# A change to a kernel

A Trainium2 kernel in raw Bass. Each change is traced through the code before it is run; then its result is given, and at the end why.

## The inputs

From the reference program:

~~~python
kernel_name = 'mk_hybrid_d1_jaxref_r4_18c4ee'
~~~

The reference program's inputs, by name, type and shape:

~~~text
L0_attn_a_x: float32 [16, 512, 256]
L0_attn_a_Wq: float32 [256, 256]
L0_attn_a_Wk: float32 [256, 256]
L0_attn_a_Wv: float32 [256, 256]
L0_attn_a_Wo: float32 [256, 256]
L0_attn_b_Wq: float32 [256, 256]
L0_attn_b_bq: float32 [256]
L0_attn_b_Wk: float32 [256, 256]
L0_attn_b_bk: float32 [256]
L0_attn_b_Wv: float32 [256, 256]
L0_attn_b_bv: float32 [256]
L0_attn_b_Wf: float32 [16, 256]
L0_attn_b_bf: float32 [16]
L0_attn_b_Wo: float32 [256, 256]
L0_attn_b_bo: float32 [256]
L0_ffn_router_w: float32 [64, 256]
L0_ffn_w_gate: float32 [64, 256, 192]
L0_ffn_w_up: float32 [64, 256, 192]
L0_ffn_w_down: float32 [64, 192, 256]
L0_ffn_ws_gate_up: float32 [256, 384]
L0_ffn_ws_down: float32 [192, 256]
~~~

## The kernel

This version passes the check below. Parts that the changes do not touch are left out, as marked.

~~~python
import math
import numpy as np
def wait(eng, sem, value):
    if not isinstance(value, int) or value > 0:
        eng.wait_ge(sem, value)
def passed_by(eng, passed):
    eng.sem_inc(passed, 1)
def walk(eng, total, trip, look_back, stages):
    deepest = max(lag for lag, _ in stages)
    lead = trip * -(-(deepest + look_back) // trip)
    def step(s, k, peeled):
        for lag, stage in stages:
# ... lines 13 to 21 left out
def turns(n, k, trip):
    return n // trip if isinstance(n, int) else (n - k) // trip
# ... lines 24 to 35 left out
def attention_project(nc, dram, x_in, wq, wk, wv, const, ahead):
# ... lines 37 to 44 left out
    S = TPB * P
# ... lines 46 to 48 left out
    with ExitStack() as ctx:
# ... lines 50 to 94 left out
        def _(sp):
# ... lines 96 to 98 left out
            def load(n, k):
# ... lines 100 to 102 left out
                if isinstance(n, int) and n == 1:
# ... lines 104 to 117 left out
            def load_first(n, k):
                if isinstance(n, int) and n in (5, 7):
# ... lines 120 to 153 left out
        def _(dve):
# ... lines 155 to 168 left out
            def rotate(n, k):
                j, u = k % TPB, k % 2
                if j == 0 and isinstance(n, int) and n == 0:
# ... lines 172 to 191 left out
        def _(act):
# ... lines 193 to 201 left out
            def evacuate_x(n, k):
# ... lines 203 to 206 left out
                if isinstance(n, int) and n < len(ahead) / 2:
                    for held, source in ahead[2 * n:2 * n + 2]:
                        act.dma_start(held, source).then_inc(ahead_loaded, 16)
            def evacuate_v(n, k):
                j, u = k % TPB, k % 2
                act.wait_ge(v_projected, n + 1)
                if j == 0:
                    wait(act, v_stored[k // TPB], 16 * turns(n, k, TRIP))
                nc.scalar.activation(v[:, k // TPB, j, :], ps_v[u][:], ACT.Copy).then_inc(v_copied, 1)
            def high(n, k):
                j, u = k % TPB, k % 2
                act.wait_ge(qk_turned, n + 1)
                if j == 0:
                    wait(act, parts_stored[k // TPB], 16 * turns(n, k, TRIP))
                nc.scalar.activation(parts[:, k // TPB, 0, :, j * P:(j + 1) * P], ps_t[u][:], ACT.Copy).then_inc(high_done, 1)
            def middle(n, k):
                j, u = k % TPB, k % 2
                act.wait_ge(rest_done, n + 1)
                nc.scalar.activation(parts[:, k // TPB, 1, :, j * P:(j + 1) * P], rest[:, u, :].rearrange("p (g t) -> p g t", g=4), ACT.Copy,
                                     scale=REST_SCALE).then_inc(mid_done, 1)
            walk(act, TILES, TRIP, TRIP, [(1, normalise), (7, middle), (2, evacuate_x), (3, evacuate_v), (5, high)])
            act.wait_ge(ahead_loaded, 16 * len(ahead))
        @block.tensor
        def _(pe):
            pe.wait_ge(ident_in, 16)
            for i in range(6):
                if i % 2 == 0:
                    pe.wait_ge(w_in[i // 2], 16)
                wait(pe, w_copied, i - 1)
                for c in range(2):
                    last = nc.tensor.transpose(ps_t[i % 2][:, c, :], w_rows[:, i, c * P:(c + 1) * P], ident[:])
                last.then_inc(w_turned, 1)
            pe.wait_ge(w_copied, 6)
            def turn_x(n, k):
                j, u = k % TPB, k % 2
                pe.wait_ge(xn_done, n + 1)
                wait(pe, xnT_done, n)
                for c in range(2):
                    last = nc.tensor.transpose(ps_x[:, c, :], xn[:, j, c * P:(c + 1) * P], ident[:])
                last.then_inc(x_turned, 1)
            def project(n, k):
                j, u = k % TPB, k % 2
                pe.wait_ge(xnT_done, n + 1)
                wait(pe, rot_done, n - 1)
                for c in range(2):
                    last = nc.tensor.matmul(ps_qk[u][:], xnT[:, u, c, :], w_qk[:, c, :], start=c == 0, stop=c == 1)
                last.then_inc(qk_projected, 1)
                wait(pe, v_copied, n - 1)
                for c in range(2):
                    last = nc.tensor.matmul(ps_v[u][:], xnT[:, u, c, :], w_v[:, c, :], start=c == 0, stop=c == 1)
                last.then_inc(v_projected, 1)
            def turn_qk(n, k):
                j, u = k % TPB, k % 2
                pe.wait_ge(qk_done, n + 1)
                wait(pe, rest_done, n - 1)
                for g in range(4):
                    last = nc.tensor.transpose(ps_t[u][:, g, :], qk[:, u, g * P:(g + 1) * P], ident[:])
                last.then_inc(qk_turned, 1)
            walk(pe, TILES, TRIP, TRIP, [(2, turn_x), (3, project), (5, turn_qk)])
def attention_mix(nc, dram, x_in, x_out, const):
    import concourse.bass as bass
    from concourse import mybir
    from contextlib import ExitStack
    fp32, fp16 = mybir.dt.float32, mybir.dt.float16
    ALU, ACT, AX = mybir.AluOpType, mybir.ActivationFunctionType, mybir.AxisListType
    P, D, H, DK, S = 128, 256, 16, 16, 512
    SEQS, QT = 16, S // P
    PAIRS = H // 2
    PERIOD = 2 * PAIRS
    TOTAL = SEQS * PAIRS
    HALF = H // 2
    VW = 2 * DK
    PART_ROWS, SHIFT_ROWS = SLOTS * DK, 2
    FILL_ROW = 32
    L_TURN, L_S, L_MIX, L_OCOPY, L_OTURN = 1, 6, 8, 9, 11
    L_ATT, L_OUT = (11, 13), (12, 14)
    def turns_in_order(order, total):
        at, n = {}, 0
        for s in range(total):
            for name, lag, every, phase in order:
                if 0 <= s - lag < TOTAL and (s - lag) % every == phase:
# ... lines 288 to 294 stand in the diff
    M_AT, S_AT = turns_in_order(M_ORDER, TOTAL + 16), turns_in_order(S_ORDER, TOTAL + 16)
    M_PERIOD, S_PERIOD = 2 * (8 * PAIRS + PAIRS // 2), 2 * (8 * PAIRS + 2 + 2 + 2)
    with ExitStack() as ctx:
        def sb(name, shape, dt=fp32):
            return ctx.enter_context(nc.sbuf_tensor("a2_" + name, shape, dt))
        def pb(name, shape, dt=fp32):
            return ctx.enter_context(nc.psum_tensor("a2_" + name, shape, dt))
        def sem(name):
            return nc.alloc_semaphore("a2_" + name)
        woT = sb("woT", [P, 2, D])
        fill = sb("fill", [P, 1])
        ident, wo_rows = const["ident_sb"], const["wo_rows"]
        qs = [const["first_qs"], const["second"][:, 0:PAIRS * S].rearrange("p (g t) -> p g t", g=PAIRS)]
        ks = [const["first_ks"], const["second"][:, PAIRS * S:2 * PAIRS * S].rearrange("p (g t) -> p g t", g=PAIRS)]
        vs = sb("vs", [P, QT, D])
        va = [sb(f"va{u}", [P, QT, H * VW]) for u in range(2)]
        xr = [sb(f"xr{u}", [P, QT, D]) for u in range(2)]
        row_max = sb("row_max", [P, 2, QT, 2, 4])
        high = sb("high", [P, QT, 2, 4], fp16)
        high_low = sb("high_low", [P, QT, 2, 2, 4])
        m_parts = sb("m_parts", [2 * HALF, 2, S], fp16)
        probs = sb("probs", [P, 2, 4, QT, S])
        o_sb = sb("o_sb", [P, 2, S])
        rden = sb("rden", [P, 2, QT, 4])
        att = sb("att", [P, 2, QT, D])
        attT = sb("attT", [P, 2, 4, P])
        xo = sb("xo", [P, 2, 2, D])
        ps_m = [pb(f"ps_m{u}", [P, S]) for u in range(M_RING)]
        ps_s = [pb(f"ps_s{u}", [P, S]) for u in range(S_RING)]
        ps_o = pb("ps_o", [P, S])
        w_turned, w_copied, fill_set = sem("w_turned"), sem("w_copied"), sem("fill_set")
        rows_set = sem("rows_set")
        va_zeroed, va_ones = sem("va_zeroed"), sem("va_ones")
        first_loaded = [[sem(f"first_loaded{u}{f}") for f in range(2)] for u in range(2)]
        v_loaded, va_done, pool_passed = sem("v_loaded"), sem("va_done"), sem("pool_passed")
        xr_loaded = [sem(f"xr_loaded{u}") for u in range(2)]
        m_even_loaded, m_odd_loaded = ([sem(f"m_{e}_loaded{f}") for f in range(2)] for e in ("even", "odd"))
        m_filled, m_drained, s_filled, s_drained = sem("m_filled"), sem("m_drained"), sem("s_filled"), sem("s_drained")
        high_set, high_wide, low_set = sem("high_set"), sem("high_wide"), sem("low_set")
        pv_done, o_copied, rden_done, added = sem("pv_done"), sem("o_copied"), sem("rden_done"), sem("added")
        stored = const["x1_stored"]
        block = ctx.enter_context(nc.Block(no_gpsimd_drain=True))
        class Pair:
            def __init__(self, base, k):
                self.base, self.k = base, k
                self.p, self.u = k % PAIRS, k // PAIRS % 2
            def count(self, per_pair, extra):
                return self.base * PERIOD * per_pair + self.k * per_pair + extra
            def ahead(self, pairs):
                return Pair(self.base, self.k + pairs)
        def turn_of(table, per_period, name, step):
            if isinstance(step.base, int):
                return table.get((name, PERIOD * step.base + step.k), -1)
            first = table[name, PERIOD + step.k]
            assert table[name, TOTAL - 2 * PERIOD + step.k] - first == (TOTAL // PERIOD - 3) * per_period
            return step.base * per_period + (first - per_period)
        def m_turn(name, step):
# ... lines 352 to 366 stand in the diff
                for lag, stage in stages:
                    if peeled and not 0 <= PERIOD * base + k - lag < TOTAL:
                        continue
                    stage(Pair(base, k - lag), Pair(base, k))
            for base in range(unrolled):
                for k in range(PERIOD):
                    step(base, k, True)
            with eng.Fori(unrolled, TOTAL // PERIOD) as base:
                for k in range(PERIOD):
                    step(base, k, False)
            for k in range(deepest):
                step(TOTAL // PERIOD, k, True)
        @block.sync
        def _(sp):
            def load_qk(b, u, f):
                for to, source in operands(dram["parts"], qs[u], ks[u], b, f):
                    sp.dma_start(to, source).then_inc(first_loaded[u][f], 16)
            def scores_read(seq, f):
                wait(sp, s_filled, s_turn("score7", seq.ahead(4 * f + 3 + L_S)) + 1)
            def load_m(seq, u, f):
                wait(sp, s_drained, s_turn("shift", seq.ahead(4 * f + 3 + L_TURN)) + 1)
                for r in range(2):
                    row, at = PART_ROWS + r, r * 4
                    sp.dma_start(qs[u][row:row + 1, f * 4:(f + 1) * 4, :], m_parts[at:at + 4, f, :]).then_inc(m_even_loaded[f], 16)
            def sequence(seq, b, u, last):
                before = seq.ahead(-PAIRS)
                first = isinstance(b, int) and b == 0
                if first:
                    load_m(seq, u, 0)
                if not last:
                    scores_read(before, 0)
                    if first:
                        sp.wait_ge(rows_set, 2)
                    load_qk(b + 1, 1 - u, 0)
                if not first:
                    load_m(seq, u, 0)
                wait(sp, va_done, b)
                sp.dma_start(vs[:], x_rows(dram["v"], b)).then_inc(v_loaded, 16)
                if not last:
                    scores_read(before, 1)
                    load_qk(b + 1, 1 - u, 1)
                load_m(seq, u, 1)
                wait(sp, added, seq.base * 4 + 2 * u - 2)
                sp.dma_start(xr[u][:], x_rows(x_in, b)).then_inc(xr_loaded[u], 16)
            def x_rows(t, b):
                return t[bass.ds(b * S, S), :].rearrange("(t p) d -> p t d", p=P)
            for u in range(2):
                sp.wait_ge(const["parts_stored"][u], 16 * SEQS // 2)
            for b in range(4):
                sequence(Pair(b // 2, b % 2 * PAIRS), b, b % 2, False)
            with sp.Fori(2, SEQS // 2 - 1) as i:
                for u in range(2):
                    sequence(Pair(i, u * PAIRS), 2 * i + u, u, False)
            for b in (SEQS - 2, SEQS - 1):
                sequence(Pair(b // 2, b % 2 * PAIRS), b, b % 2, b == SEQS - 1)
            for q in range(2):
                sp.wait_ge(stored[q], 16)
            sp.dma_start(const["ahead_x"][:].rearrange("p (t d) -> p t d", d=D), x_rows(x_out, 0)).then_inc(const["ahead_loaded"], 16)
        @block.gpsimd
        def _(pool):
            def heads_of(u):
                return va[u][:].rearrange("p t (h w) -> p t h w", w=VW)
            nc.gpsimd.memset(fill[:], -1.0).then_inc(fill_set, 1)
            pool.wait_ge(fill_set, 1)
            for u in range(2):
                nc.gpsimd.memset(va[u][:], 0.0).then_inc(va_zeroed, 1)
            pool.wait_ge(va_zeroed, 2)
            for u in range(2):
                nc.gpsimd.memset(heads_of(u)[:, :, :, DK:DK + 1], 1.0).then_inc(va_ones, 1)
            pool.wait_ge(va_ones, 2)
            def split(n, step):
                if n.k % 4 != 3:
                    return
                group = n.k // 4
                pool.wait_ge(m_drained, m_turn("max7", n) + 1)
                passed_by(pool, pool_passed)
                nc.gpsimd.tensor_copy(high[:], row_max[:, group % 2]).then_inc(high_set, 1)
                pool.wait_ge(high_set, quarter(n))
                passed_by(pool, pool_passed)
                nc.gpsimd.tensor_copy(high_low[:, :, :, 0, :], high[:]).then_inc(high_wide, 1)
                pool.wait_ge(high_wide, quarter(n))
                nc.gpsimd.tensor_tensor(high_low[:, :, :, 1, :], row_max[:, group % 2], high_low[:, :, :, 0, :], ALU.subtract).then_inc(low_set, 1)
            def load_odd(n, step):
                if n.k % 4 != 3:
                    return
                f = n.p // 4
                pool.wait_ge(s_drained, s_turn("shift", step) + 1)
                passed_by(pool, pool_passed)
                for r in range(2):
                    row, at = EDGE + PART_ROWS + r, HALF + r * 4
                    pool.dma_start(qs[n.u][row:row + 1, f * 4:(f + 1) * 4, :], m_parts[at:at + 4, f, :]).then_inc(m_odd_loaded[f], 16)
            def spread(n, step):
                if n.p != 0:
                    return
                pool.wait_ge(v_loaded, eighth(n, 16))
                wait(pool, pv_done, n.count(2, -2 * PAIRS))
                passed_by(pool, pool_passed)
                for t in range(QT):
                    last = nc.gpsimd.tensor_copy(heads_of(n.u)[:, t, :, 0:DK], vs[:, t, :].rearrange("p (h d) -> p h d", d=DK))
                last.then_inc(va_done, 1)
            def quarter(n):
                return n.base * (PERIOD // 4) + n.k // 4 + 1
            def eighth(n, per):
                return n.base * (PERIOD // PAIRS * per) + (n.k // PAIRS + 1) * per
            def residual(q):
                def stage(n, step):
                    if n.p != PAIRS - 1:
                        return
                    pool.wait_ge(s_drained, s_turn(f"out{q}", n.ahead(L_OUT[q])) + 1)
                    if q == 0:
                        pool.wait_ge(xr_loaded[n.u], n.base * 16 + n.k // PERIOD * 16 + 16)
                    passed_by(pool, pool_passed)
                    nc.gpsimd.tensor_tensor(xo[:, q], xo[:, q], xr[n.u][:, 2 * q:2 * q + 2, :], ALU.add).then_inc(added, 1)
                return stage
            def store(q):
                def stage(n, step):
                    if n.p != PAIRS - 1:
                        return
                    pool.wait_ge(added, eighth(n, 2) - 1 + q)
                    row = n.base * (2 * S) + (n.k // PAIRS) * S + q * 2 * P
                    pool.dma_start(x_out[bass.ds(row, 2 * P), :].rearrange("(t p) d -> p t d", p=P), xo[:, q]).then_inc(stored[q], 16)
                return stage
            walk_pairs(pool, [(L_TURN, split), (L_TURN, load_odd), (L_S, spread), (L_OUT[0] + 1, residual(0)), (L_OUT[0] + 1, store(0)),
                              (L_OUT[1] + 1, residual(1)), (L_OUT[1] + 1, store(1))])
        @block.tensor
        def _(pe):
            for c in range(2):
                for i in range(2):
                    last = nc.tensor.transpose(ps_s[0][:, (2 * c + i) * P:(2 * c + i + 1) * P], wo_rows[:, i, c * P:(c + 1) * P], ident[:])
            last.then_inc(w_turned, 1)
            def max_products(t):
                def stage(n, step):
                    u = n.u
# ... lines 500 to 506 stand in the diff
                                         start=True, stop=True).then_inc(m_filled, 1)
                return stage
            def turn_shift(n, step):
                if n.p % 4 != 3:
                    return
                pe.wait_ge(w_copied, 1)
                pe.wait_ge(low_set, n.base * (PERIOD // 4) + n.k // 4 + 1)
                wait(pe, s_drained, s_free("shift", step))
                bank = s_bank("shift", step)
                for t in range(QT):
                    last = nc.tensor.transpose(bank[0:2 * HALF, t * P:(t + 1) * P], high_low[:, t].rearrange("p e r g -> p (e r g)"), ident[:])
                last.then_inc(s_filled, 1)
            def scores(t):
                def stage(n, step):
                    u = n.u
                    if n.p % 4 == 0 and t == 0:
                        f = n.p // 4
                        pe.wait_ge(m_even_loaded[f], n.base * 64 + n.k // PAIRS * 32 + 32)
                        pe.wait_ge(m_odd_loaded[f], n.base * 64 + n.k // PAIRS * 32 + 32)
                    names = [f"score{2 * t + e}" for e in range(2)]
                    wait(pe, s_drained, s_free(names[1], step))
                    for e in range(2):
                        rows = slice(EDGE * e, EDGE * e + PART_ROWS + SHIFT_ROWS)
                        nc.tensor.matmul(s_bank(names[e], step)[:], ks[u][rows, n.p, t * P:(t + 1) * P], qs[u][rows, n.p, :],
                                         start=True, stop=True).then_inc(s_filled, 1)
                return stage
            def mix_values(second):
                def stage(n, step):
                    t = 2 * (n.k % 2) + second
                    group = n.k // 2
                    if t == 0:
                        pe.wait_ge(s_drained, s_turn("score7", n.ahead(1 + L_S)) + 1)
                        wait(pe, o_copied, n.base * (PERIOD // 2) + group)
                        if n.p == 0:
                            pe.wait_ge(va_done, n.base * 2 + n.k // PAIRS + 1)
                    h0 = 4 * (n.p // 2)
                    for j in range(4):
                        last = nc.tensor.matmul(ps_o[VW * j:VW * (j + 1), :], va[n.u][:, t, (h0 + j) * VW:(h0 + j + 1) * VW],
                                                probs[:, group % 2, j, t, :], start=t == 0, stop=t == QT - 1)
                    last.then_inc(pv_done, 1)
                return stage
            def turn_output(n, step):
                if n.p % 2 != 1:
# ... lines 550 to 556 stand in the diff
                last.then_inc(m_filled, 1)
            def turn_att(q):
                def stage(n, step):
                    if n.p != PAIRS - 1:
                        return
                    pe.wait_ge(m_drained, m_turn("output", n.ahead(L_OTURN)) + 1)
                    wait(pe, s_drained, s_free(f"att{q}", step))
                    bank = s_bank(f"att{q}", step)
                    for t in range(2):
                        for c in range(2):
                            at = (2 * t + c) * P
                            last = nc.tensor.transpose(bank[:, at:at + P], att[:, n.u, 2 * q + t, c * P:(c + 1) * P], ident[:])
                    last.then_inc(s_filled, 1)
                return stage
            def project(q):
                def stage(n, step):
                    if n.p != PAIRS - 1:
                        return
                    pe.wait_ge(s_drained, s_turn(f"att{q}", n.ahead(L_ATT[q])) + 1)
                    wait(pe, s_drained, s_free(f"out{q}", step))
                    bank = s_bank(f"out{q}", step)
                    for t in range(2):
                        for c in range(2):
# ... lines 580 to 588 stand in the diff
            def maxima(t):
                def stage(n, step):
                    for e in range(2):
                        name = f"max{2 * t + e}"
                        dve.wait_ge(m_filled, m_turn(name, step) + 1)
                        nc.vector.tensor_reduce(row_max[:, n.k // 4 % 2, t, e, n.p % 4:n.p % 4 + 1], m_bank(name, step)[:], AX.X, ALU.max).then_inc(m_drained, 1)
                return stage
            def normalise(n, step):
                if n.p % 2 != 1:
                    return
                group = n.k // 2
                dve.wait_ge(m_filled, m_turn("output", step) + 1)
                heads = m_bank("output", step)[:].rearrange("p (t j w) -> p t j w", t=QT, w=VW)
                nc.vector.reciprocal(rden[:, group % 2], heads[:, :, :, DK]).then_inc(rden_done, 1)
                dve.wait_ge(rden_done, n.base * (PERIOD // 2) + group + 1)
                h0 = 4 * (n.p // 2)
                dst = att[:, n.u, :, h0 * DK:(h0 + 4) * DK].rearrange("p t (j d) -> p t j d", d=DK)
                over = rden[:, group % 2].rearrange("p t (j o) -> p t j o", o=1).to_broadcast([P, QT, 4, DK])
                nc.vector.tensor_tensor(dst, heads[:, :, :, 0:DK], over, ALU.mult).then_inc(m_drained, 1)
            walk_pairs(dve, [(0, maxima(0)), (0, maxima(1)), (L_OTURN, normalise), (0, maxima(2)), (0, maxima(3))], unrolled=2)
        @block.scalar
        def _(act):
            act.wait_ge(w_turned, 1)
            nc.scalar.activation(woT[:], ps_s[0][:].rearrange("p (c a) -> p c a", c=2), ACT.Copy).then_inc(w_copied, 1)
            act.wait_ge(fill_set, 1)
            for k in range(2):
                act.wait_ge(const["parts_stored"][k], 16 * SEQS // 2)
            for e in range(2):
                at = slice(EDGE * e + FILL_ROW, EDGE * (e + 1))
                source = fill[at, :].rearrange("p (g t) -> p g t", g=1).to_broadcast([EDGE - FILL_ROW, PAIRS, S])
                nc.scalar.activation(ks[1][at, :, :], source, ACT.Copy).then_inc(rows_set, 1)
            def exponentials(i):
                def stage(n, step):
                    group, j, t = n.k // 2, 2 * (n.k % 2) + i % 2, i // 2
                    if j == 0:
                        wait(act, pv_done, n.count(2, t + 1 - 2 * QT))
                    name = f"score{i}"
                    act.wait_ge(s_filled, s_turn(name, step) + 1)
                    nc.scalar.activation(probs[:, group % 2, j, t, :], s_bank(name, step)[:], ACT.Exp, scale=DK ** -0.5).then_inc(s_drained, 1)
                return stage
            def copy_shift(n, step):
                if n.p % 4 != 3:
                    return
                f = n.p // 4
                act.wait_ge(s_filled, s_turn("shift", step) + 1)
                wait(act, m_even_loaded[f], n.base * 64 + n.k // PAIRS * 32)
                wait(act, m_odd_loaded[f], n.base * 64 + n.k // PAIRS * 32)
                nc.scalar.activation(m_parts[:, f, :], s_bank("shift", step)[0:2 * HALF, :], ACT.Copy).then_inc(s_drained, 1)
            def copy_output(n, step):
                if n.p % 2 != 1:
                    return
                group = n.k // 2
                act.wait_ge(pv_done, n.count(2, 2))
                wait(act, m_filled, m_turn("output", n.ahead(L_OTURN - 4)) + 1)
                nc.scalar.activation(o_sb[:, group % 2, :], ps_o[:], ACT.Copy).then_inc(o_copied, 1)
            def copy_att(q):
                def stage(n, step):
                    if n.p != PAIRS - 1:
                        return
                    act.wait_ge(s_filled, s_turn(f"att{q}", step) + 1)
                    nc.scalar.activation(attT[:, q], s_bank(f"att{q}", step)[:].rearrange("p (a b) -> p a b", b=P), ACT.Copy).then_inc(s_drained, 1)
                return stage
            def copy_out(q):
                def stage(n, step):
                    if n.p != PAIRS - 1:
                        return
                    act.wait_ge(s_filled, s_turn(f"out{q}", step) + 1)
                    wait(act, stored[q], n.base * 32 + n.k // PAIRS * 16)
                    nc.scalar.activation(xo[:, q], s_bank(f"out{q}", step)[:].rearrange("p (t d) -> p t d", d=D), ACT.Copy).then_inc(s_drained, 1)
                return stage
            walk_pairs(act, [(L_OCOPY, copy_output)] + [(L_S, exponentials(i)) for i in range(4)] + [(L_TURN, copy_shift)]
                       + [(L_S, exponentials(i)) for i in range(4, 8)] + [(L_ATT[0], copy_att(0)), (L_ATT[1], copy_att(1))]
                       + [(L_OUT[0], copy_out(0)), (L_OUT[1], copy_out(1))])
def moe_front(nc, tag, dram, x_in, x_out, const):
    from concourse import mybir
    from contextlib import ExitStack
    fp32, bf16 = mybir.dt.float32, mybir.dt.bfloat16
    ALU, ACT, AX = mybir.AluOpType, mybir.ActivationFunctionType, mybir.AxisListType
    P, D, T, E, SF, CAP = 128, 256, 8192, 64, 192, 128
    SR = SF - P
    TILES, TPR = T // P, 4
    ROUNDS, S = TILES // TPR, TPR * P
# ... lines 671 to 677 left out
    L_NORM, L_LOGITS, L_GATE = 1, 2, 3
# ... lines 679 to 1078 left out
def moe_experts(nc, tag, dram, x_out, const):
# ... lines 1080 to 1085 left out
    PAIRS, C = E // 2, 2
# ... lines 1087 to 1091 left out
    L_SAME, L_TURN, L_GU, L_TURN_H, L_DOWN, L_SCATTER = 2, 3, 4, 5, 6, 7
# ... lines 1093 to 1347 left out
def forget_attention(nc, x_in, x_out, const):
# ... lines 1349 to 1359 left out
    ROWS, HALVES, PAIR = 4, 2, 2
    HOLD = 18
    RAMP = 8
    L_NORM, L_TURN, L_VF, L_LOGS, L_FEED, L_PHI, L_UPTO, L_EXPAND, L_S, L_PV, L_OUT, L_ADD = 1, 2, 3, 4, 6, 7, 8, 10, 11, 12, 13, 14
    def place(h):
        return h % 8 // PAIR * 4 + h // 8 * PAIR + h % PAIR
    with ExitStack() as ctx:
# ... lines 1367 to 1409 left out
        ps_s = [pb(f"ps_s{u}", [P, HALVES, PAIR * P]) for u in range(ROWS)]
# ... lines 1411 to 1478 left out
        def _(dve):
# ... lines 1480 to 1517 left out
            def weigh(r):
                def stage(n):
# ... lines 1520 to 1524 left out
                    nc.vector.tensor_tensor(weight[:, n % 2, heads, :], ps_s[r][:].rearrange("p h (j t) -> p (h j) t", t=P),
# ... lines 1526 to 1539 left out
            in_turn([(L_ADD, all_but_last(add)), (L_ADD - 1, only_last(add)), (0, statistics), (0, aggregate), (L_NORM, normalise), (L_PHI, features),
                     (L_S, weigh(0)), (L_S, weigh(1)), (L_S, weigh(2)), (L_OUT, all_but_last(invert)), (L_OUT, all_but_last(divide)),
                     (L_OUT - 1, only_last(invert)), (L_OUT - 1, only_last(divide)), (L_S, weigh(3)), (L_VF, negative_gates), (L_LOGS, gate_logs)])
# ... lines 1543 to 1597 left out
        def _(pe):
# ... lines 1599 to 1637 left out
            def scores(n):
                sg, g = n // SG, n % SG
                pe.wait_ge(phi_done, SG * (sg + 1))
                wait(pe, weight_done, ROWS * n)
                for half in range(HALVES):
                    for r in range(ROWS):
                        rows = slice(32 * r, 32 * r + 32)
                        last = nc.tensor.matmul(ps_s[r][:, half, :], kT[rows, sg % 2, half, g * P:(g + 1) * P],
                                                q_bd[rows, sg % 2, half, g, :, :].rearrange("p j t -> p (j t)"), start=True, stop=True)
                last.then_inc(s_ready, 1)
            def mix_values(n):
                pe.wait_ge(weight_done, ROWS * (n + 1))
                wait(pe, o_copied, n)
                for i in range(4):
                    for j in range(4):
                        h = 4 * i + j
                        last = nc.tensor.matmul(ps_o[VW * j:VW * (j + 1), i, :], v_aug[:, n % VB, h, :], weight[:, n % 2, place(h), :], start=True, stop=True)
                last.then_inc(o_ready, 1)
# ... lines 1656 to 1677 left out
            in_turn([(L_TURN - 1, turn_early), (L_VF, project_values), (L_S, scores), (L_PV, mix_values), (L_TURN, turn_x), (L_OUT, all_but_last(turn_output)), (L_OUT - 1, only_last(turn_output)),
# ... lines 1679 to 1725 left out
def program(nc, a):
# ... lines 1727 to 1729 left out
    P, D, T, E, SEQS, S = 128, 256, 8192, 64, 16, 512
# ... lines 1731 to 1756 left out
    with nc.cleanup_on_exit(), ExitStack() as ctx:
# ... lines 1758 to 1763 left out
        with (nc.sbuf_tensor("first_qs", [P, 8, S], fp16) as first_qs, nc.sbuf_tensor("first_ks", [P, 8, S], fp16) as first_ks,
              nc.sbuf_tensor("second", [P, 2 * 24 * S], fp16) as second):
# ... lines 1766 to 1777 left out
def constants():
    P, S, DK, T = 128, 512, 16, 8192
# ... lines 1780 to 1784 left out
    step, col = p // 8, p % 8
# ... lines 1786 to 1814 left out
~~~

## The check

Each version is built for the chip and then run in the instruction-level simulator with its race detector on. The run must end, and the outputs must be finite and agree with the reference within bounds. A version can fail by a data race, a semaphore race, a deadlock, NaN or inf, wrong values, a read of memory that it has not written, or a refusal by the build. The simulator fills memory that was never written with NaN and refuses most reads of bytes that still belong to an earlier tile. The race detector takes semaphore waits and drains, with what follows from them, as order. Queue order serves between TensorE's matmuls and transposes, except in the row-tile case below; on another engine it does not order a compute instruction's write after an earlier compute instruction's read, whatever the distance. It also counts as data races, when nothing orders them, two engines on one PSUM bank and 32-partition quadrant, reads included; two matmuls from different row tiles of one tiling mode into one bank and quadrant; and two Pool instructions in which different Q7 cores both read or both write the same 16 partitions, the cores being counted from each operand's start partition. A wait on an engine's compute instruction covers its earlier compute instructions. Most reads of SBUF or PSUM bytes last written under another tensor's name are refused, padding included.

## Change 1, to the kernel above

~~~diff
--- before.py
+++ after.py
@@ -288,7 +288,7 @@
                     at[name, s] = n
                     n += 1
         return at
-    M_RING, S_RING = 4, 3
+    M_RING, S_RING = 3, 4
     M_ORDER = [(f"max{i}", 0, 1, 0) for i in range(4)] + [("output", L_OTURN, 2, 1)] + [(f"max{i}", 0, 1, 0) for i in range(4, 8)]
     S_ORDER = ([(f"score{i}", L_S, 1, 0) for i in range(4)] + [("shift", L_TURN, 4, 3)] + [(f"score{i}", L_S, 1, 0) for i in range(4, 8)]
                + [(f"att{q}", L_ATT[q], PAIRS, PAIRS - 1) for q in range(2)] + [(f"out{q}", L_OUT[q], PAIRS, PAIRS - 1) for q in range(2)])
@@ -352,15 +352,17 @@
             return turn_of(M_AT, M_PERIOD, name, step)
         def s_turn(name, step):
             return turn_of(S_AT, S_PERIOD, name, step)
+        def m_place(name, step):
+            return M_AT[name, PERIOD * step.base + step.k if isinstance(step.base, int) else PERIOD + step.k] % M_PERIOD
         def m_bank(name, step):
+            return ps_m[m_place(name, step) % M_RING]
+        def m_free(name, step):
+            return m_turn(name, step) + 1 - (M_RING if m_place(name, step) >= M_PERIOD % M_RING else M_PERIOD % M_RING)
+        def s_bank(name, step):
             s = step.k if not isinstance(step.base, int) else PERIOD * step.base + step.k
-            return ps_m[M_AT[name, s if isinstance(step.base, int) else PERIOD + s] % M_RING]
-        def s_place(name, step):
-            return S_AT[name, PERIOD * step.base + step.k if isinstance(step.base, int) else PERIOD + step.k] % S_PERIOD
-        def s_bank(name, step):
-            return ps_s[s_place(name, step) % S_RING]
+            return ps_s[S_AT[name, s if isinstance(step.base, int) else PERIOD + s] % S_RING]
         def s_free(name, step):
-            return s_turn(name, step) + 1 - (S_RING if s_place(name, step) >= S_PERIOD % S_RING else S_PERIOD % S_RING)
+            return s_turn(name, step) + 1 - S_RING
         def walk_pairs(eng, stages, unrolled=1):
             deepest = max(lag for lag, _ in stages)
             def step(base, k, peeled):
@@ -500,7 +502,7 @@
                     if n.p % 4 == 0 and t == 0:
                         wait(pe, first_loaded[u][n.p // 4], 16 * 4 * SLOTS * (n.base + u))
                     names = [f"max{2 * t + e}" for e in range(2)]
-                    wait(pe, m_drained, m_turn(names[1], step) + 1 - M_RING)
+                    wait(pe, m_drained, m_free(names[0] if m_place(names[0], step) < M_PERIOD % M_RING else names[1], step))
                     for e in range(2):
                         rows = slice(EDGE * e, EDGE * e + PART_ROWS)
                         nc.tensor.matmul(m_bank(names[e], step)[:], qs[u][rows, n.p, t * P:(t + 1) * P], ks[u][rows, n.p, :],
@@ -550,7 +552,7 @@
                     return
                 group = n.k // 2
                 pe.wait_ge(o_copied, n.base * (PERIOD // 2) + group + 1)
-                wait(pe, m_drained, m_turn("output", step) + 1 - M_RING)
+                wait(pe, m_drained, m_free("output", step))
                 bank = m_bank("output", step)
                 for t in range(QT):
                     last = nc.tensor.transpose(bank[:, t * P:(t + 1) * P], o_sb[:, group % 2, t * P:(t + 1) * P], ident[:])
@@ -580,9 +582,9 @@
                             last = nc.tensor.matmul(bank[:, t * D:(t + 1) * D], attT[:, q, 2 * t + c, :], woT[:, c, :], start=c == 0, stop=c == 1)
                     last.then_inc(s_filled, 1)
                 return stage
-            walk_pairs(pe, [(L_MIX + 1, mix_values(1)), (L_S, scores(0)), (0, max_products(0)), (0, max_products(1)), (L_S, scores(1)),
+            walk_pairs(pe, [(L_MIX + 1, mix_values(1)), (0, max_products(0)), (L_S, scores(0)), (L_S, scores(1)), (0, max_products(1)),
                             (L_OTURN, turn_output), (L_MIX, mix_values(0)), (L_TURN, turn_shift),
-                            (L_S, scores(2)), (0, max_products(2)), (0, max_products(3)), (L_S, scores(3)),
+                            (0, max_products(2)), (L_S, scores(2)), (L_S, scores(3)), (0, max_products(3)),
                             (L_ATT[0], turn_att(0)), (L_ATT[1], turn_att(1)), (L_OUT[0], project(0)), (L_OUT[1], project(1))])
         @block.vector
         def _(dve):
~~~

### Trace

1. The hunks, in order.
- Rings: `M_RING, S_RING = 3, 4`, so `ps_m` has three banks and `ps_s` has four.
- Helpers: `m_place`, a new `m_bank` and `m_free` give the M ring the wrap at the period. `s_bank` and `s_free` become the plain modulo form, and `s_place` is removed.
- `max_products`: the wait on `m_drained` takes `m_free` of `names[0]` or of `names[1]`, chosen by place.
- `turn_output`: the wait on `m_drained` uses `m_free("output", step)`.
- PE walk list: `max_products` and `scores` change places within each half of a step. The queue touched is TensorE's, and the semaphores are `m_filled`, `s_filled`, `m_drained` and `s_drained`.

2. Space. `ps_m`, `ps_s` and `ps_o` are [128, 512] fp32, one 2 KiB bank each. The sum was 4+3+1 = 8 and is now 3+4+1 = 8. The Trainium skill's page on PSUM gives eight banks per partition, so they fit.

3. Does anything still call the removed `s_place`? The printed callers use `s_turn`, `s_bank` and `s_free` only. `s_place` was used inside the old `s_bank` and `s_free`, and both are rewritten.

4. The S ring. `S_PERIOD = 2 * (64 + 2 + 2 + 2)` = 140, and 140 % 4 = 0. A turn n therefore always has bank n % 4, also in the loop, where the table's second period stands for the later ones. The previous holder of the bank is turn n-4, and `s_turn + 1 - 4` = n-3 drains covers turns 0..n-4.
For `scores(t)` the wait is for `names[1]`, at turn n+1: n-2 drains, which covers turn n-3, the holder before n+1, and turn n-4, the holder before n. Both turns of the pair are outside that count, so the S side is consistent.

5. Order of S issue in PE: scores(0), scores(1), shift, scores(2), scores(3), att, out. `S_ORDER` is score0-3, shift, score4-7, att, out, so it matches. For M, PE issues max0-1, max2-3, output, max4-5, max6-7, which is `M_ORDER`. DVE's list is maxima(0), maxima(1), normalise, maxima(2), maxima(3), in the same order. Counting drains by turn is valid.

6. Bank reuse on the M ring. `M_PERIOD = 2 * (8 * 8 + 8 // 2)` = 136, and 136 % 3 = 1. The bank is place % 3 with place = turn % 136.
- Place 135 is bank 0 and the next turn, place 0, is also bank 0, one turn apart.
- Place 1 (bank 1) follows place 133, four turns apart. Place 2 follows place 134, also four apart.
- `m_free` returns turn + 1 - 1 = turn for place 0 and turn - 2 for every other place.
As a rule for when a bank is free, this is right. Place 0 must have all earlier turns drained, its immediate predecessor included.

7. Does that requirement fit the pairs? `max_products(t)` waits once, before `for e in range(2)`, and then issues both products. If `names[0]` has place 0 at turn n, the wait is for n drains, and turns 0..n-1 were all issued earlier. If `names[1]` has place 0 at turn n+1, the wait is for n+1 drains, which includes turn n, a product of this same stage that stands after the wait. So the question is which name lands on place 0.

8. Running `turns_in_order` by hand. Each step gives eight max turns. `("output", L_OTURN, 2, 1)` with `L_OTURN` = 11 adds one where s-11 ≥ 0 and (s-11) % 2 = 1, that is s = 12, 14, 16, and so on.
- s = 0..11: 12 × 8 = 96 turns, numbered 0..95.
- s = 12: nine turns, 96..104.
- s = 13: eight, 105..112.
- s = 14: nine, 113..121.
- s = 15: eight, 122..129.
- s = 16: max0..max3 = 130..133, output = 134, max4 = 135, max5 = 136, max6 = 137, max7 = 138.
So turn 136, place 0, is `max5`, which is `names[1]` of `max_products(2)`.

9. The wait at that stage. `walk_pairs(pe, ...)` has `unrolled=1`, so s = 16 is the first trip of `Fori(1, 8)` at k = 0. `m_place("max4")` = `M_AT["max4", 16] % 136` = 135, which is not below 136 % 3 = 1, so the conditional picks `names[1]`. `m_turn("max5")` = base × 136 + (136 - 136) = base × 136. `m_place("max5")` = 0, so `m_free` = base × 136 + 1 - 1 = base × 136. At base 1, PE waits for `m_drained` ≥ 136.

10. Who can raise `m_drained` to 136? Its increments are in `maxima` and `normalise`, one per turn. The 136th is the drain of turn 135, `max4` of s = 16. DVE does `dve.wait_ge(m_filled, m_turn(name, step) + 1)` = 136 before that `tensor_reduce`.
`m_filled` is raised only in `max_products` and `turn_output`. By then PE has issued turns 0..134, so `m_filled` stops at 135. The 136th increment belongs to the `max4` matmul, which stands behind PE's own wait in PE's stream. PE waits for DVE and DVE waits for PE.

11. Could an earlier place 0 stop it sooner, or a different count avoid it? Turn 0 is `max0` of s = 0, place 0, where `m_free` = 0 and `wait` skips a value of 0. `names[0]` is chosen there, and that is harmless. No other turn before 136 has place 0. The initial period is six turns short of 136, and this shift is what places the wrap on `max5`. The assertion in `turn_of` holds: s = 96 against s = 16 differs by 5 × 136, and (8 - 3) × 136 is the same.

12. The remaining places, briefly. `turn_output` at s = 16 is turn 134, so it waits for 132 drains, turns 0..131, all issued before it: no stall. Its place is never 0 in the steady pattern, since outputs at k = 0, 2, ..., 14 have places 134, 15, 32, and so on. The first shift, S turn 0, reuses `ps_s[0]`, where the weights were turned; `pe.wait_ge(w_copied, 1)` closes that.

13. Weighing. The bank arithmetic separates accesses correctly, so no data race comes from the wrap. The single wait ahead of the pair demands a drain of its own first product, at s = 16 in `max_products(2)`. The values there are fixed by the table, so the stop occurs on every schedule and before any output is complete. The forecast is a deadlock between the TensorE and VectorE streams.

Verdict before the run: it deadlocks (chance of passing: 3 in 100).

### Result

The version deadlocked.

~~~text
DeadlockException: Deadlock detected!
simulate(): machine quiescent with 22 timeline(s) still parked — deadlock:
  core 0 I-1949: parked on SemWait { wait: SyncWait { sync_type: semaphore, id: 138, ant_name: Some("a2_s_filled"), wait_mode: sem_ge_imm, wait_value: Some(100), wait_reg: None }, receive_overhead_ns: 0 }
  core 0 I-2468: parked on SemWait { wait: SyncWait { sync_type: semaphore, id: 137, ant_name: Some("a2_m_drained"), wait_mode: sem_ge_reg, wait_value: None, wait_reg: Some("Pool_tmp_2465") }, receive_overhead_ns: 8 }
  core 0 I-3138: parked on SemWait { wait: SyncWait { sync_type: semaphore, id: 137, ant_name: Some("a2_m_drained"), wait_mode: sem_ge_reg, wait_value: None, wait_reg: Some("PE_tmp_3079") }, receive_overhead_ns: 29 }
  core 0 I-4611: parked on SemWait { wait: SyncWait { sync_type: semaphore, id: 136, ant_name: Some("a2_m_filled"), wait_mode: sem_ge_imm, wait_value: Some(136), wait_reg: None }, receive_overhead_ns: 7 }
[cut]
~~~

## Trying a fix

Steps 7 to 10 found this fault. I-4611 is VectorE parked on a2_m_filled for 136, max4's product; I-3138 is TensorE on a2_m_drained through PE_tmp_3079, likely also 136. Each product needs its own m_free wait immediately before it.

~~~diff
--- before.py
+++ after.py
@@ -503,6 +503,6 @@
                         wait(pe, first_loaded[u][n.p // 4], 16 * 4 * SLOTS * (n.base + u))
                     names = [f"max{2 * t + e}" for e in range(2)]
-                    wait(pe, m_drained, m_free(names[0] if m_place(names[0], step) < M_PERIOD % M_RING else names[1], step))
                     for e in range(2):
+                        wait(pe, m_drained, m_free(names[e], step))
                         rows = slice(EDGE * e, EDGE * e + PART_ROWS)
                         nc.tensor.matmul(m_bank(names[e], step)[:], qs[u][rows, n.p, t * P:(t + 1) * P], ks[u][rows, n.p, :],
~~~

With max4 issued before the wait of max5, VectorE can supply drain 136. Every other place waits for turn - 2 drains, all of earlier products, and the last holder of its bank is covered. The tail ends at place 135, so no further wrap occurs. The S ring keeps its order and divides its period. What remains is a hidden fault in the moved stages or left-out lines, and the extra register waits; both look small. Chance of passing: 90 in 100.

The patched version passed the check.

The pass confirms that a wait before each product ends the stop and that the wrapped M ring runs with no race reported; the patched version was not run on a chip. The patch cures the fault and keeps the ring sizes and the new walk order. At place 0 `max5` still waits for the drain of `max4`, so those two cannot overlap, which is the change's own bank rule. The printed code shows no second place to mend: `turn_output` issues one turn per wait. The moved stages were not tested alone.

## Why change 1 failed

The rule comes from the code: a wait that stands before a pair must not count a drain of that pair. Where both products of a pair fall in one bank, as `max4` and `max5` do at the wrap, a wait for the first one's drain has to stand between them.

In the passing kernel M had four banks and 136 % 4 = 0. Its S ring wrapped by 140 % 3 = 2, so a pair's wait never counted its own first product. A chip would stall on the same semaphores (not run).

The trace in hindsight. The forecast of a deadlock was right, and steps 8 to 10 decided it. Recounted, the turns are 96 through step 11 of the kernel, then nine, eight, nine and eight to turn 129, and `max0` to `max3` plus the output fill 130 to 134. Step 4's S count (140 % 4 = 0) and step 12's output places are consistent with the pass of the patched version, which leaves those lines alone. Step 6's rule for a free bank also stands there unchanged; the one wait before the pair became one wait before each product, each with its own `m_free`.

To carry over. When a ring's length does not divide the turns per period and one wait guards a pair of products, compute the wait at the wrap for both positions in the pair, and check that it never counts a drain of the pair's own first product.
